# A change to a kernel

A Trainium2 kernel in Tile. Each change is traced through the code before it is run; then its result is given, and at the end why.

## The kernel

This version passes the check below. Parts that the changes do not touch are left out, as marked.

~~~python
from contextlib import ExitStack
import concourse.bass as bass
import concourse.tile as tile
from concourse import mybir
from concourse.bass import ds
from concourse.masks import make_identity
from concourse._compat import with_exitstack
F32 = mybir.dt.float32
I32 = mybir.dt.int32
BF16 = mybir.dt.bfloat16
F8 = mybir.dt.float8e4
AF = mybir.ActivationFunctionType
# ... lines 13 to 17 left out
E = 212500
P = 128
T = (N + P - 1) // P
# ... lines 21 to 30 left out
NG = (U + GS - 1) // GS
# ... lines 32 to 42 left out
EP = max((U * (T - 1) + U + WF) * P + 1, CP * P)
GT = 7
XW = D + H
# ... lines 46 to 51 left out
def gnn_kernel(ctx, tc, a, out):
# ... lines 53 to 108 left out
    def psum(shape, tag, name):
        pool, banks = ps_now
        return pool.tile(shape, F32, tag=tag, name=name, bufs=banks[tag])
# ... lines 112 to 169 left out
    with tc.tile_pool(name="edges", bufs=1) as ep:
# ... lines 171 to 191 left out
        tail = lambda t: t[E:EP, :].rearrange("(p f) o -> p (f o)", p=1)
        SY.dma_start(tail(src_e), pad)
        SY.dma_start(tail(ew_e), pad)
# ... lines 195 to 198 left out
        SY.dma_start(tail(dst_e), pad2)
# ... lines 200 to 203 left out
        pf = psum([P, P], "mm", "pf")
# ... lines 205 to 208 left out
    with tc.If(r_unsorted > 0):
        sort_edges(tc, a, dram, psum, ident, None, src_e, ew_e, dst_e)
# ... lines 211 to 254 left out
    def chunks(out, x, on):
        o = out.rearrange("p (r b) -> p r b", b=RC)
        for b0 in range(0, RC, 4):
            n = min(4, RC - b0)
            px = psum([P, 4, P], "b", "px")
# ... lines 260 to 283 left out
    def prepared(wp):
# ... lines 285 to 296 left out
        before = dst_e[RC * P - 1:RC * P, :]
# ... lines 298 to 342 left out
        p2 = psum([P, P], "mm", "p2")
# ... lines 344 to 352 left out
        at = wp.tile([1, T], F32, name="at")
        V.scalar_tensor_tensor(at, flag, -float(2 * T), ord_, op0=ALU.mult, op1=ALU.add)
        V.tensor_scalar_add(at, at, float(2 * T - 1))
        yield
        pfl = psum([P, P], "mm", "pfl")
        PE.matmul(pfl[:, :T], ones[0:1, :], flag, start=True, stop=True)
        p3 = psum([P, P], "mm", "p3")
        PE.transpose(p3[:T, 0:1], at, ident[0:1, 0:1])
# ... lines 361 to 393 left out
    def before_gat1(dp, t0, x):
        at = slice(t0, t0 + GT)
        st = dp.tile([P, GT, V.BN_STATS_DIM], F32, name="st")
# ... lines 397 to 403 left out
        rs = RS[:, at]
# ... lines 405 to 407 left out
        V.scalar_tensor_tensor(NM[:, at], mv[:, :, 0], -1.0, rs, op0=ALU.mult, op1=ALU.mult)
        yield
        pm = psum([P, 512], "h", "pm")[:, :GT * (HID + 2)].rearrange("p (t c) -> p t c", t=GT)
        for j0, n in ((0, 4), (4, GT - 4)):
# ... lines 412 to 417 left out
            pt = psum([P, 4, P], "t", "pt")
# ... lines 419 to 430 left out
        V.tensor_copy(AM[:, at, :], pm[:, :, HID:])
        yield
        V.tensor_copy(r[:, :, HID + 1:], AM[:, at, 0:1])
# ... lines 434 to 448 left out
        gens, live, more, turn = iter(gens), [], True, 0
# ... lines 450 to 459 left out
    with tc.manual_schedule(), tc.tile_pool(name="prepared", bufs=1) as wp, \
            tc.tile_pool(name="before", bufs=3) as dp:
# ... lines 462 to 465 left out
        with tc.tile_pool(name="fold", bufs=1) as fp:
            for wx, rows_, cols, n in ((w1x, P, HID, "1"), (w2x, HID, D, "2")):
                pt = psum([P, P], "mm", "pt")
# ... lines 469 to 471 left out
                pv = psum([P, P], "mm", "pv")
                PE.matmul(pv[:rows_, :2], wt, avs[n], start=True, stop=True)
                V.tensor_copy(wx[:, cols:cols + 2], pv[:rows_, :2])
            pt = psum([P, P], "mm", "pt")
# ... lines 476 to 478 left out
            pv = psum([P, P], "mm", "pv")
            PE.matmul(pv, wt, wo, start=True, stop=True)
            V.tensor_add(wres, pv, ident)
            pv = psum([P, P], "mm", "pv")
# ... lines 483 to 490 left out
    with tc.tile_pool(name="prep", bufs=1) as pp:
        n_over = nc.values_load(NOV[0:1, 0:1], min_val=0, max_val=T)
        with tc.For_i(0, n_over) as i:
# ... lines 494 to 503 left out
            r0 = lower(pp, first, tg, P, "pa")
# ... lines 505 to 508 left out
            V.tensor_sub(dg, r1, r0)
            V.tensor_copy(ROWG[:, ds(t, 1)], r0)
            V.tensor_copy(DEGG[:, ds(t, 1)], dg)
            pt = psum([P, P], "mm", "pt")
# ... lines 513 to 520 left out
    def w_(shape, name, bufs=None):
        return work.tile(shape, F32, name=name, bufs=bufs)
    def norm(src, rs, nm):
        st = w_([P, V.BN_STATS_DIM], "st")
# ... lines 525 to 550 left out
    def transposed(src, cols=D):
        pt = psum([P, 512], "mm", "pt")
# ... lines 553 to 569 left out
    def gat_begin(t, hT, wx, c, table):
        pm = psum([P, 512], "mm", "pm")
# ... lines 572 to 604 left out
    def after_gat2(t, r, x):
# ... lines 606 to 612 left out
        pm = psum([P, 512], "mm", "pm")
# ... lines 614 to 632 left out
    def after_attn(t, r, x):
# ... lines 634 to 642 left out
        pt = psum([P, 512], "mm", "pt")
# ... lines 644 to 649 left out
        po = psum([P, 512], "mm", "po")[:, :D]
# ... lines 651 to 659 left out
        pt = psum([P, 512], "mm", "pt")
# ... lines 661 to 665 left out
        pf = psum([P, FF // P, P], "mm", "pf")
# ... lines 667 to 673 left out
        p2 = psum([P, 512], "mm", "p2")[:, :D]
# ... lines 675 to 688 left out
        pm = psum([P, 512], "mm", "pm")
# ... lines 690 to 694 left out
    def after_max(t, r, x):
        yield
        hT = yield from transposed(act_norm(t, x))
        pm = psum([P, 512], "mm", "pm")
# ... lines 699 to 708 left out
        ph = psum([P, 512], "mm", "ph")
# ... lines 710 to 715 left out
        pu = psum([P, 512], "mm", "pu")
# ... lines 717 to 740 left out
    def listed(table, c, begin, chunk, wid, ew=False, dt=F32):
        with tc.tile_pool(name="loop", bufs=1) as lp, tc.tile_pool(name="edge", bufs=1) as ed:
            acc = lp.tile([P, XW], F32, name="l_acc")
# ... lines 744 to 749 left out
            at = lp.tile([P, 1], F32, name="l_at")
# ... lines 751 to 753 left out
            st = {"acc": acc, "m": m, "s": s, "ad": adt, "q": qt, "q3": q3, "h": hr, "deg": deg, "ed": ed,
                  "res": res}
            n_over = nc.values_load(NOV[0:1, 0:1], min_val=0, max_val=T)
            with tc.For_i(0, n_over) as i:
# ... lines 758 to 760 left out
                V.tensor_copy(at, ROWG[:, ds(t, 1)])
                V.tensor_copy(deg, DEGG[:, ds(t, 1)])
                V.tensor_copy(rem, deg)
                with tc.For_i(0, n):
                    pos = lp.tile([P, K], F32, name="l_pos")
                    V.tensor_scalar(pos, jslot, at, float(E - 1), op0=ALU.add, op1=ALU.min)
# ... lines 767 to 790 left out
                    V.tensor_scalar_add(at, at, float(K))
# ... lines 792 to 794 left out
    def gat_listed(table, c):
        def begin(t, st):
            h, m, s, acc, ad, res = (st[k] for k in ("h", "m", "s", "acc", "ad", "res"))
            SY.dma_start(h[:, :c + 2], table[ds(t * P, P), :])
            V.tensor_copy(ad, AD[:, ds(t, 1)])
            V.tensor_copy(acc[:, :c], h[:, :c])
            V.memset(s[:, 0:1], 1.0)
            V.tensor_copy(m[:, 0:1], MX[:, ds(t, 1)])
            def end():
                V.tensor_copy(res[:, :c], acc[:, :c])
                V.tensor_copy(res[:, c:c + 1], s[:, 0:1])
            return end
        def chunk(g, mk, ng, st):
            m, s, acc, ad, ed = (st["m"][:, 0:1], st["s"][:, 0:1], st["acc"][:, :c], st["ad"],
# ... lines 809 to 819 left out
            ex = ed.tile([P, K], F32, name="ex")
# ... lines 821 to 830 left out
            V.scalar_tensor_tensor(acc, acc, corr, red[:, :c], op0=ALU.mult, op1=ALU.add)
        listed(table, c + 2, begin, chunk, c + 1)
    def attn_listed():
        def begin(t, st):
            SY.dma_start(st["q3"], tq[ds(t * P, P), :])
            joined(st["q"], st["q3"], D)
            V.memset(st["acc"], 0.0)
            V.memset(st["m"], -BIG)
            def end():
                V.tensor_copy(st["res"], st["acc"])
            return end
        def chunk(g, mk, ng, st):
            m, acc, q, ed = st["m"], st["acc"], st["q"], st["ed"]
# ... lines 844 to 863 left out
            a3 = acc.rearrange("p (h d) -> p h d", h=H)
            V.tensor_mul(a3, a3, corr.unsqueeze(2).to_broadcast([P, H, HV]))
            V.tensor_add(acc, acc, red)
        listed(tkv, D + XW, begin, chunk, XW)
    def plain_listed(table, c, init, ew, chunk):
        def begin(t, st):
            V.memset(st["acc"], init)
            def end():
                V.tensor_copy(st["res"][:, :D], st["acc"][:, :D])
# ... lines 873 to 876 left out
        listed(table, c, begin, whole, D + 1, ew=ew)
    def max_chunk(g, mk, ng, st):
        acc, ew, ed = st["acc"][:, :D], st["ew"], st["ed"]
        for j in range(K):
            V.scalar_tensor_tensor(g[:, j, :], st["ww"], ew[:, j:j + 1], g[:, j, :],
                                   op0=ALU.mult, op1=ALU.add)
        V.tensor_add(g, g, ng.unsqueeze(2).to_broadcast([P, K, D]))
        red = ed.tile([P, D], F32, name="red")
        V.reduce_max(red, over_slots(g), AX.X)
        V.tensor_max(acc, acc, red)
    def sum_chunk(g, mk, ng, st):
        acc, ed = st["acc"][:, :D], st["ed"]
        V.tensor_mul(g, g, mk.unsqueeze(2).to_broadcast([P, K, D]))
        red = ed.tile([P, D], F32, name="red")
        V.reduce_sum(red, over_slots(g), AX.X)
        V.tensor_add(acc, acc, red)
    def chunks_of(u):
        return min(U, CH - u * U)
    def groups_of(u):
        n = chunks_of(u)
        return [(c, min(GS, n - c)) for c in range(0, n, GS)]
    def by4(tag, name):
        return psum([P, 512], tag, name).rearrange("p (j e) -> p j e", e=P)
    def one_hot(out, pm):
        S.activation(out, pm[:, :out.shape[1], :], AF.Relu, scale=-1.0, bias=ones[:, 0:1],
                     saturate=False)
    def per_node(f, c, n):
        pm = by4("pm", "pm_st")
        PE.matmul(pm[:, :n, :].rearrange("p j e -> p (j e)"), NF, f[:, c * P:(c + n) * P],
                  start=True, stop=True)
        return pm
    def per_edge(f, c, n):
        pm = by4("pm", "pm_se")
        for j in range(n):
            PE.matmul(pm[:, j, :], f[:, (c + j) * P:(c + j + 1) * P], NF, start=True, stop=True)
        return pm
    RG = 4
    RU = RG * NG
    def last_rows(pool):
        tn_i = pool.tile([T, 1], I32, name="tn_i", bufs=1)
        V.tensor_scalar(tn_i, nid_i[:T, 0:1], -P, None, op0=ALU.mult)
        tn1 = pool.tile([T, 1], F32, name="tn1", bufs=1)
        V.tensor_copy(tn1, tn_i)
        yield
        n = 4 * P
        o1 = pool.tile([T, n], BF16, name="lo1", bufs=1)
        V.memset(o1, 1.0)
        for c0 in range(0, EW, n):
            n = min(n, EW - c0)
            rd_ = pool.tile([T, 4 * P + 1], F32, name="lrd")
            k = max(0, WB * P - c0)
            if k:
                V.memset(rd_[0:1, :k], -1.0)
            if k < n + 1:
                e0 = c0 + k - WB * P
                SY.dma_start(rd_[0:1, k:n + 1],
                             dst_e[e0:e0 + n + 1 - k, :].rearrange("(p f) o -> p (f o)", p=1))
            at1 = dst_e[(U - WB) * P + c0:(U - WB) * P + c0 + 1, :]
            SY.dma_start(rd_[1:, :n + 1],
                         bass.AP(at1.tensor, at1.offset, [[U * P, T - 1], [1, n + 1]]))
            for i in range(4):
                yield
            lst = pool.tile([T, 4 * P], F32, name="lst")[:, :n]
            V.tensor_tensor(lst, rd_[:, 1:n + 1], rd_[:, :n], ALU.not_equal)
            yield
            dl = pool.tile([T, 4 * P], F32, name="ldl")[:, :n]
            V.tensor_scalar(dl, rd_[:, :n], tn1, FAR, op0=ALU.add, op1=ALU.min)
            yield
            V.tensor_scalar(dl, dl, -1.0, -FAR, op0=ALU.max, op1=ALU.add)
            yield
            V.tensor_tensor(dl, dl, lst, ALU.mult)
            yield
            V.tensor_scalar_add(dl, dl, FAR)
            yield
            xb = pool.tile([T, 4 * P], BF16, name="lxb")[:, :n]
            S.copy(xb, dl)
            hi, lo = yield from square(pool, dl, [T, n], f"lq{n}")
            for k, y in enumerate((o1[:, :n], o1[:, :n], xb, hi, lo)):
                SY.dma_start(last_d[:, k, c0:c0 + n], y)
            yield
# ... lines 957 to 968 stand in the diff
            yield
        def x_load(self, t):
            if self.source is not None:
                self.x[t] = features(self.source, t, self.width)
            yield
        def gather(self, u, i):
            c, n = groups_of(u)[i]
            g = self.pool.tile([P, GS, self.wid], self.dt, name="g", bufs=self.bufs)
            for j in range(n):
                k = u * U + c + j
                GP.indirect_dma_start(
                    out=g[:, j, :], out_offset=None, in_=self.table,
                    in_offset=bass.IndirectOffsetOnAxis(ap=IDX[:, k:k + 1], axis=0))
            self.gs[u, i] = g
            yield
        def one_hots(self, u, name):
            return self.pool.tile([P, VW, P], F8, name=name)
        def node_hots(self, u):
            st = self.one_hots(u, "st")
            SY.dma_start(st.rearrange("p w n -> p (w n)"), st_d[u])
            return st
        def tile_load(self, t):
            if self.made:
                se = self.se[t] = self.one_hots(t, "se")
                SY.dma_start(se.rearrange("p w n -> p (w n)"), se_d[t])
            else:
                f = self.fa[t] = self.pool.tile([5, EW], BF16, name="fa")
                SY.dma_start(f, self.feats[t])
            yield
        def batches(self, t):
            ws = [w for w in range(VW) if 0 <= t * U + w - WB < CH]
            return [ws[i:i + 4] for i in range(0, len(ws), 4)]
# ... lines 1001 to 1008 stand in the diff
            elif b == 0:
                self.se[t] = self.one_hots(t, "se")
                if t in (0, T - 1):
                    V.memset(self.se[t], 0.0)
            if not self.made:
                pm = per_edge(self.fa[t], ws[0], len(ws))
            yield
            if not self.whole:
                se = self.se[t][:, at, :]
            if self.made:
                S.copy(se, self.se[t][:, at, :])
            else:
                one_hot(se, pm)
            if not self.whole and b == n - 1:
                SY.dma_start(se_d[t], self.se[t].rearrange("p w n -> p (w n)"))
            yield
            for j, w in enumerate(ws):
                x, i = self.rhs[t * U + w - WB]
                m = x.shape[2]
                PE.matmul(acc[:, :m], se[:, j, :], x[:, i, :], start=(b == 0 and j == 0),
# ... lines 1029 to 1035 stand in the diff
            r = yield from self.result(t, acc)
            yield
            yield from post(t, r, self.x.pop(t, None))
        def listed_too(self, t, r):
            w = self.wids
            V.copy_predicated(r[:, :w], FLAG[:, t:t + 1].to_broadcast([P, w]), self.gt[:, :w])
        def summed(self, acc, w):
            r = self.pool.tile([P, XW], F32, name="r")
            if self.whole:
                S.copy(r[:, :w], acc[:, :w])
                yield
            else:
                r3 = self.pool.tile([P, 2, XW], F32, name="r3")
                S.copy(r3[:, :, :w], acc[:, w:3 * w].rearrange("p (i c) -> p i c", i=2))
                yield
                V.tensor_add(r[:, :w], acc[:, :w], r3[:, 0, :w])
                V.tensor_add(r[:, :w], r[:, :w], r3[:, 1, :w])
            return r
    def edge_pass(name, table, wid, dt, wids, work_of, post, extra=()):
        nonlocal ps_now
        w = work_of
        with tc.tile_pool(name=name, bufs=2) as pool, \
                tc.tile_pool(name="ps_" + name, bufs=1, space=PSUM) as pp, tc.manual_schedule():
            ps_now, w.pool, w.table, w.wid, w.dt, w.wids = (pp, w.banks), pool, table, wid, dt, wids
            cal = {}
            def at(r, rank, g):
                cal.setdefault(r, []).append((rank, g))
# ... lines 1063 to 1079 stand in the diff
                at(rt + RU - 4, 1, w.ends(u, post))
            for g in extra:
                at(0, 1, g(pool))
            live, r = [], min(cal)
            while live or cal:
                live += cal.pop(r, [])
                live.sort(key=lambda g: g[0])
                live = [g for g in live if next(g[1], live) is not live]
                r += 1
    def nodes_of(pool, u):
        f = pool.tile([5, EW], BF16, name="fe", bufs=2)
        SY.dma_start(f[:, :U * P], feat_d[u, :, WB * P:(WB + U) * P])
        if u > 0:
            SY.dma_start(f[:, U * P:(U + WF) * P], feat_d[u - 1, :, (WB + U) * P:])
        if u + 1 < T:
            SY.dma_start(f[:, (U + WF) * P:], feat_d[u + 1, :, :WB * P])
        return f
    def spread(u, f, sts, c, n, each):
        todo = [(u, c, c, n)]
        if u > 0 and c < WF:
            todo.append((u - 1, c, U + c, min(n, WF - c)))
        lo = max(c, U - WB)
        if u + 1 < T and lo < c + n:
            todo.append((u + 1, lo, U + WF + lo - (U - WB), c + n - lo))
        pm = {}
        lag = 0 if f is None else 2
        for i in range(len(todo) + lag):
            if i >= lag:
                t, c0, at, m = todo[i - lag]
                for j in range(m):
                    each(c0 + j, t, sts[:, at + j, :], i == lag and j == 0,
                         i == len(todo) + lag - 1 and j == m - 1)
            if lag and 1 <= i <= len(todo):
                _, _, at, m = todo[i - 1]
                one_hot(sts[:, at:at + m, :], pm[i - 1])
            if lag and i < len(todo):
                pm[i] = per_node(f, todo[i][2], todo[i][3])
            if lag or i == len(todo) - 1:
                yield
    def edges_of(pool, u, k, h):
        g = -(-U // k)
        n = pool.tile([g * h, (k + 2) * P + 1], BF16, name="n0")
        d = first_d[0, u * U * P:u * U * P + 1]
        SY.dma_start(n, bass.AP(d.tensor, d.offset,
                                [[k * P, g], [0, h], [1, (k + 2) * P + 1]]))
        return n
    def logits(pool, k, h, u):
        g = -(-U // k)
        lg = pool.tile([P, k, g + 2, h], F32, name="lg", bufs=4)
        n = chunks_of(u)
        if n < U:
            V.memset(lg, 0.0)
        else:
            for c in range(U, g * k + 1):
                V.memset(lg[:, c % k, 1 + c // k, :], 0.0)
        if u == 0:
            V.memset(lg[:, k - 1, 0, :], 0.0)
        return lg
    def neighbours(lgs, u, k):
        lg = lgs[u]
        if u > 0:
            S.copy(lg[:, k - 1, 0, :], lgs[u - 1][:, (U - 1) % k, 1 + (U - 1) // k, :])
        if u + 1 < T:
            S.copy(lg[:, U % k, 1 + U // k, :], lgs[u + 1][:, 0, 1, :])
    def node_max(pool, lg, n0, k, h, pb):
        g = -(-U // k)
        r, w = g * h, (k + 2) * P
        fw = pool.tile([r, w], F32, name="fw")
        todo = None
        def forward():
            s0, n, lt = todo
            V.tensor_tensor_scan(fw[:, s0 * P:(s0 + n) * P], n0[:, s0 * P:(s0 + n) * P],
                                 lt[:r, :n, :].rearrange("p j e -> p (j e)"),
                                 fw[:, s0 * P - 1:s0 * P] if s0 else 0.0,
                                 op0=ALU.add, op1=ALU.max)
        for s0 in range(0, k + 2, 4):
            n = min(4, k + 2 - s0)
            if todo:
                forward()
            lt = by4("pm", "lt")
            for s in range(s0, s0 + n):
                g0 = (s - 1) // k + 1
                PE.transpose(lt[:r, s - s0, :],
                             lg[:, (s - 1) % k, g0:g0 + g, :].rearrange("p g h -> p (g h)"), ident)
            todo = s0, n, lt
            yield
        forward()
        yield
        bw = pool.tile([r, w - P], F32, name="bw")
        V.tensor_tensor_scan(bw[:, ::-1], n0[:, P + 1:w + 1][:, ::-1], fw[:, P:][:, ::-1], 0.0,
                             op0=ALU.add, op1=ALU.max)
        yield
        pb = pb[:, :k * r].rearrange("p (s r) -> p s r", s=k)
        for s in range(k):
            PE.transpose(pb[:, s, :], bw[:, s * P:(s + 1) * P], ident[:r, :r])
        yield
        return pb.rearrange("p s (g h) -> p s g h", g=g)
    def split_in_place(out, x, w):
        a, b, c = (out[..., i * w:(i + 1) * w] for i in range(3))
        S.copy(a, x)
        yield
        V.tensor_tensor(x, x, a, ALU.subtract)
        S.copy(b, x)
        yield
        V.tensor_tensor(c, x, b, ALU.subtract)
    class gat(Pass):
        chain_at, e2_at, tile_at = RU + 5, range(RU + 13, 2 * RU + 1, 2), 2 * RU
        def __init__(self, c, source=None):
# ... lines 1188 to 1193 stand in the diff
        def load(self, u):
            if self.made:
                self.f[u] = None
                self.st[u] = self.node_hots(u)
            else:
                self.f[u] = nodes_of(self.pool, u)
            yield
        def load2(self, u):
            self.n0[u] = edges_of(self.pool, u, 1, 1)
            yield
        def e1(self, u, i):
            pool, c = self.pool, self.c
            if i == 0:
                self.lg[u] = logits(pool, 1, 1, u)
                self.ex = psum([P, 512], "ex", "ex")
                if not self.made:
                    self.st[u] = self.one_hots(u, "st")
                    if u in (0, T - 1):
                        V.memset(self.st[u], 0.0)
            lg, ex = self.lg[u], self.ex
            last = chunks_of(u) - 1
            c0, n = groups_of(u)[i]
            def each(k, t, st, first, stop):
                PE.matmul(ex[:, 6 * k:6 * k + 6], st,
                          ADX[:, t, :, :].rearrange("p s v -> p (s v)"),
                          start=(first and c0 == 0), stop=(stop and c0 + n - 1 == last))
            yield from spread(u, self.f[u], self.st[u], c0, n, each)
            S.copy(lg[:, 0, 1 + c0:1 + c0 + n, :], self.gs[u, i][:, :n, c + 1:c + 2])
            if c0 + n - 1 == last:
                if not self.made:
                    SY.dma_start(st_d[u], self.st[u].rearrange("p w n -> p (w n)"))
                am = self.am[u] = pool.tile([P, U, 2], F32, name="am", bufs=3)
                n = last + 1
                V.tensor_reduce(am[:, :n, :],
                                ex[:, :6 * n].rearrange("p (c s v) -> p c v s", s=3, v=2),
                                AX.X, ALU.add)
            yield
        def chain(self, u):
            pool, c = self.pool, self.c
            n = chunks_of(u)
            am, lg = self.am[u], self.lg[u]
            neighbours(self.lg, u, 1)
            yield
            ps_ = psum([P, 512], "ex", "pbx")
            pb = yield from node_max(pool, lg, self.n0[u], 1, 1, ps_)
            ml = pool.tile([P, 2, U], F32, name="ml")
            V.tensor_tensor(ml[:, 0, :n], am[:, :n, 0], pb[:, 0, :n, 0], ALU.add)
            V.tensor_tensor(ml[:, 1, :n], am[:, :n, 0], lg[:, 0, 1:1 + n, 0], ALU.add)
            V.scalar_tensor_tensor(ml[:, :, :n], ml[:, :, :n], 0.2, ml[:, :, :n],
                                   op0=ALU.mult, op1=ALU.max)
            V.tensor_max(ml[:, 0, :n], ml[:, 0, :n], am[:, :n, 1])
            d = pool.tile([P, 2, U], F32, name="d")
            V.tensor_tensor(d[:, 0, :n], ml[:, 1, :n], ml[:, 0, :n], ALU.subtract)
            V.tensor_tensor(d[:, 1, :n], am[:, :n, 1], ml[:, 0, :n], ALU.subtract)
            p = self.p[u] = ps_[:, 256:256 + 2 * U].rearrange("p (i c) -> p i c", i=2)
            S.activation(p[:, :, :n], d[:, :, :n], AF.Exp)
            yield
            lo = self.lo[u] = pool.tile([P, U, 2], F32, name="lo")
            fi = FIRST[:, u * U:u * U + n]
            V.tensor_mul(lo[:, :n, 0], p[:, 1, :n], fi)
            S.copy(lo[:, :n, 1], fi)
            yield
        def e2(self, u, i):
            pool, c, w = self.pool, self.c, self.w
            c0, m = groups_of(u)[i]
            if self.whole:
                xs = pool.tile([P, GS, w], F32, name="xf", bufs=14)
                x = xs[:, :m, :]
            else:
                x = psum([P, 512], "x", "x")[:, :m * w].rearrange("p (j c) -> p j c", c=w)
            V.tensor_mul(x[:, :, :c + 1], self.gs[u, i][:, :m, :c + 1],
                         self.p[u][:, 0, c0:c0 + m].unsqueeze(2).to_broadcast([P, m, c + 1]))
            if self.whole:
                S.copy(x[:, :, c + 1:], self.lo[u][:, c0:c0 + m, :])
            else:
                yield
                S.copy(x[:, :, c + 1:], self.lo[u][:, c0:c0 + m, :])
                xs = pool.tile([P, GS, 3 * w], BF16, name="xs", bufs=12)
                yield from split_in_place(xs[:, :m, :], x, w)
            for j in range(m):
                self.rhs[u * U + c0 + j] = xs, j
            yield
        def tile_load(self, t):
            yield from super().tile_load(t)
            hs = self.hs[t] = self.pool.tile([P, self.c + 2], F32, name="hs_", bufs=3)
            SY.dma_start(hs, self.table[rows(t), :])
            yield
        def result(self, t, acc):
            pool, c, w = self.pool, self.c, self.w
            r = yield from self.summed(acc, w)
            corr = pool.tile([P, 1], F32, name="corr")
            V.tensor_sub(corr, r[:, c + 1:c + 2], r[:, c + 2:c + 3])
            V.tensor_scalar_add(corr, corr, 1.0)
            V.scalar_tensor_tensor(r[:, :c + 1], self.hs[t][:, :c + 1], corr, r[:, :c + 1],
                                   op0=ALU.mult, op1=ALU.add)
            self.listed_too(t, r)
            return r
    class attn(Pass):
# ... lines 1292 to 1297 stand in the diff
            self.lg, self.q, self.p = {}, {}, {}
        def load(self, u):
            self.st[u] = self.node_hots(u)
            for t in (u, u + 1):
                if t < T and t not in self.q:
                    self.q[t] = self.pool.tile([P, 3 * D], BF16, name="q", bufs=5)
                    SY.dma_start(self.q[t], tq[rows(t), :])
            yield
        def load2(self, u):
            self.n0[u] = edges_of(self.pool, u, 3, H)
            yield
        def e1(self, u, i):
            pool = self.pool
            if i == 0:
                self.lg[u] = logits(pool, 3, H, u)
            lg = self.lg[u]
            c0, n = groups_of(u)[i]
            qe = []
            def each(k, t, st, first, stop):
                if first:
                    qe.append(by4("qe", "qe"))
                for s in range(3):
                    PE.matmul(qe[0][:, k - c0, :], st, self.q[t][:, s * D:(s + 1) * D],
                              start=(first and s == 0), stop=(stop and s == 2))
            yield from spread(u, None, self.st[u], c0, n, each)
            k = self.gs[u, i][:, :n, 0:D]
            V.tensor_mul(k, qe[0][:, :n, :], k)
            V.reduce_sum(lg[:, :n, 1 + i, :], k.rearrange("p k (h d) -> p k h d", h=H), AX.X)
            yield
        def chain(self, u):
            pool = self.pool
            lg = self.lg[u]
            neighbours(self.lg, u, 3)
            yield
            ps_ = psum([P, 512], "ex", "pbx")
            pb = yield from node_max(pool, lg, self.n0[u], 3, H, ps_)
            g = -(-U // 3)
            d = pool.tile([P, 3, g, H], F32, name="d")
            V.tensor_tensor(d, lg[:, :, 1:g + 1, :], pb, ALU.subtract)
            p = self.p[u] = ps_[:, 256:256 + 3 * g * H].rearrange("p (g s h) -> p g s h", s=3, h=H)
            S.activation(p, d.rearrange("p s g h -> p g s h"), AF.Exp)
            yield
        def e2(self, u, i):
            pool = self.pool
            c0, m = groups_of(u)[i]
            v = self.gs[u, i][:, :m, D:].rearrange("p k (h d) -> p k h d", h=H)
            pi = self.p[u][:, i, :m, :].unsqueeze(3).to_broadcast([P, m, H, HV])
            xs = pool.tile([P, GS, XW], F32, name="xf", bufs=14)
            V.tensor_mul(xs[:, :m, :].rearrange("p k (h d) -> p k h d", h=H), v, pi)
            for j in range(m):
                self.rhs[u * U + c0 + j] = xs, j
            yield
        def result(self, t, acc):
            r = yield from self.summed(acc, XW)
            self.listed_too(t, r)
# ... lines 1353 to 1359 stand in the diff
            self.prev, self.w, self.fm = 0.0, {}, {}
        def load(self, u):
            pool = self.pool
            e0, n = u * U * P, chunks_of(u) * P
            w = self.w[u] = pool.tile([9, U * P], BF16, name="w", bufs=3)
            for i in range(3):
                SY.dma_start(w[3 * i:3 * i + 3, :n], ewf_d[:, e0:e0 + n])
            n0 = self.n0[u] = pool.tile([P, U * P], BF16, name="n0", bufs=3)
            SY.dma_start(n0[:, :n], first_d[0, P + e0:P + e0 + n].partition_broadcast(P))
            yield
        def e1(self, u, i):
            pool = self.pool
            c0, m = groups_of(u)[i]
            cols = slice(c0 * P, (c0 + m) * P)
            g = self.gs[u, i]
            pg = psum([P, 512], "pg", "pg")[:, :m * P]
            for j in range(m):
                PE.matmul(pg[:, j * P:(j + 1) * P], g[:, j, :], ident, is_transpose=True,
                          start=(j == 0), stop=False)
            PE.matmul(pg, WW, self.w[u][:, cols], start=False, stop=True)
            yield
            fm = pool.tile([P, GS, P], F32, name="fm", bufs=4)
            V.tensor_tensor_scan(fm[:, :m, :].rearrange("p j e -> p (j e)"), self.n0[u][:, cols],
                                 pg, self.prev, op0=ALU.add, op1=ALU.max)
            self.prev = fm[:, m - 1, P - 1:P]
            yield
            pt = by4("x", "pt_f")
            for j in range(m):
                PE.transpose(pt[:, j, :], fm[:, j, :], ident)
            yield
            ft = pool.tile([P, GS, D + 1], F32, name="xf", bufs=12)
            V.memset(ft[:, :, D:], 1.0)
            S.copy(ft[:, :m, :D], pt[:, :m, :])
            for j in range(m):
                self.rhs[u * U + c0 + j] = ft, j
            yield
        def result(self, t, acc):
            r = yield from self.summed(acc, D + 1)
            self.listed_too(t, r)
# ... lines 1399 to 1405 stand in the diff
        def e1(self, u, i):
            c0, m = groups_of(u)[i]
            for j in range(m):
                self.rhs[u * U + c0 + j] = self.gs[u, i], j
            yield
    gat_listed(t1, HID)
    edge_pass("gat1", t1, HID + 2, F32, HID + 1, gat(HID), after_gat1, [last_rows])
    gat_listed(t2, D)
    edge_pass("gat2", t2, D + 2, F32, D + 1, gat(D, a["x"]), after_gat2)
    attn_listed()
    edge_pass("attn", tkv, D + XW, F32, XW, attn(), after_attn)
    with tc.tile_pool(name="wwp", bufs=1) as wp:
        ww = wp.tile([P, D], F32, name="ww")
        SY.dma_start(ww, a["L2_gnn_Wm"][2 * D, :].partition_broadcast(P))
        def with_ww(g, mk, ng, st):
            st["ww"] = ww
            max_chunk(g, mk, ng, st)
        plain_listed(ts_, D, -BIG, True, with_ww)
    edge_pass("max", ts_, D, F32, D + 1, maximum(), after_max)
    plain_listed(th, D + 1, 0.0, False, sum_chunk)
    edge_pass("sum", th, D + 1, F32, D + 1, total(), after_sum)
def sort_edges(tc, a, dram, psum, ident, tri, src_e, ew_e, dst_e):
    nc = tc.nc
    V, S, G, PE, SY = nc.vector, nc.scalar, nc.gpsimd, nc.tensor, nc.sync
    B = SP_
    cnt_d = dram.tile([NP, 1], F32, name="cnt_d")
    start_d = dram.tile([NP, 1], F32, name="start_d")
    rank_d = dram.tile([E, 1], F32, name="rank_d")
    def at(ix):
        return bass.IndirectOffsetOnAxis(ap=ix[:, 0:1], axis=0)
    def col(ap, e, n):
        return ap[ds(e, n)].rearrange("(p o) -> p o", o=1)
    with tc.tile_pool(name="sort", bufs=1) as sp:
        low = sp.tile([B, B], F32, name="low")
        V.memset(low, 1.0)
        G.affine_select(out=low, in_=low, compare_op=ALU.is_gt, fill=0.0, base=0,
                        pattern=[[-1, B]], channel_multiplier=1)
        zero = sp.tile([P, T], F32, name="zero")
        V.memset(zero, 0.0)
        SY.dma_start(cnt_d.rearrange("(p t) o -> p (t o)", p=P), zero)
        with tc.For_i(0, E, B) as e:
            dc = sp.tile([B, 1], I32, name="dc")
            SY.dma_start(dc, col(a["dst"], e, B))
            dr = sp.tile([B, B], I32, name="dr")
            SY.dma_start(dr, a["dst"][ds(e, B)].partition_broadcast(B))
            dcf = sp.tile([B, 1], F32, name="dcf")
            V.tensor_copy(dcf, dc)
            same = sp.tile([B, B], F32, name="same")
            V.tensor_scalar(same, dr, dcf, None, op0=ALU.is_equal)
            tot = sp.tile([B, 1], F32, name="tot")
            V.reduce_sum(tot, same, AX.X)
            V.tensor_mul(same, same, low)
            rk = sp.tile([B, 1], F32, name="rk")
            V.reduce_sum(rk, same, AX.X)
            c0 = sp.tile([B, 1], F32, name="c0")
            G.indirect_dma_start(out=c0, out_offset=None, in_=cnt_d, in_offset=at(dc))
            last = sp.tile([B, 1], F32, name="last")
            V.scalar_tensor_tensor(last, rk, 1.0, tot, op0=ALU.add, op1=ALU.is_lt)
            V.scalar_tensor_tensor(last, last, float(NP), dcf, op0=ALU.mult, op1=ALU.add)
            to = sp.tile([B, 1], I32, name="to")
            V.tensor_copy(to, last)
            V.tensor_add(rk, rk, c0)
            V.tensor_add(tot, tot, c0)
            SY.dma_start(rank_d[ds(e, B), :], rk)
            G.indirect_dma_start(out=cnt_d, out_offset=at(to), in_=tot, in_offset=None,
                                 bounds_check=NP - 1, oob_is_err=False)
        cnt = sp.tile([P, T], F32, name="cnt")
        SY.dma_start(cnt, cnt_d.rearrange("(p t) o -> p (t o)", p=P))
        run = sp.tile([P, T], F32, name="run")
        V.tensor_tensor_scan(run, cnt, zero, 0.0, op0=ALU.add, op1=ALU.add)
        pt = psum([P, P], "mm", "pt")
        PE.transpose(pt[:1, :], run[:, T - 1:T], ident)
        tots = sp.tile([1, P], F32, name="tots")
        V.tensor_copy(tots, pt[:1, :])
        zrow = sp.tile([1, P], F32, name="zrow")
        V.memset(zrow, 0.0)
        runs = sp.tile([1, P], F32, name="runs")
        V.tensor_tensor_scan(runs, tots, zrow, 0.0, op0=ALU.add, op1=ALU.add)
        V.tensor_sub(runs, runs, tots)
        pb = psum([P, P], "mm", "pb")
# ... lines 1486 to 1491 left out
        with tc.For_i(0, E, B) as e:
# ... lines 1493 to 1501 left out
            G.indirect_dma_start(out=s0, out_offset=None, in_=start_d, in_offset=at(dc))
# ... lines 1503 to 1508 left out
            for dst, val in ((dst_e, dcf), (src_e, scf), (ew_e, wc)):
                G.indirect_dma_start(out=dst, out_offset=at(to), in_=val, in_offset=None,
# ... lines 1511 to 1536 left out
~~~

## The check

Each version is built for the chip and then run in the instruction-level simulator with its race detector on. The run must end, and the outputs must be finite and agree with the reference within bounds. A version can fail by a data race, a semaphore race, a deadlock, NaN or inf, wrong values, a read of memory that it has not written, or a refusal by the build. The simulator fills memory that was never written with NaN and refuses most reads of bytes that still belong to an earlier tile. Tile gives a tile its slot at its first write; tiles of one tag take their slots in the order in which the code first writes them, while other ready work may be reordered; a deadlock over slots is found when the kernel is built. The race detector takes semaphore waits and drains, with what follows from them, as order. Queue order serves between TensorE's matmuls and transposes, except in the row-tile case below; on another engine it does not order a compute instruction's write after an earlier compute instruction's read, whatever the distance. It also counts as data races, when nothing orders them, two engines on one PSUM bank and 32-partition quadrant, reads included; two matmuls from different row tiles of one tiling mode into one bank and quadrant; and two Pool instructions in which different Q7 cores both read or both write the same 16 partitions, the cores being counted from each operand's start partition. A wait on an engine's compute instruction covers its earlier compute instructions. Most reads of SBUF or PSUM bytes last written under another tensor's name are refused, padding included.

## Change 1, to the kernel above

~~~diff
--- before.py
+++ after.py
@@ -957,12 +957,13 @@
     class Pass:
         feats, bufs = feat_d, 18
         chain_at, e2_at, tile_at = None, None, None
+        tail, e2_last = (0, 0, 0), None
         banks = {}
         source, width = None, D
         made, whole = True, True
         def __init__(self):
             self.rhs, self.gs, self.f, self.fa, self.x, self.n0 = {}, {}, {}, {}, {}, {}
-            self.st, self.se = {}, {}
+            self.st, self.se, self.acc = {}, {}, {}
         def load(self, u):
             yield
         def load2(self, u):
@@ -1001,8 +1002,8 @@
         def batch(self, t, b, n):
             ws = self.batches(t)[b]
             if b == 0:
-                self.acc = psum([P, 512], "acc", "acc")
-            acc = self.acc
+                self.acc[t] = psum([P, 512], "acc", "acc")
+            acc = self.acc[t]
             at = slice(ws[0], ws[-1] + 1)
             if self.whole:
                 se = self.pool.tile([P, 4, P], F32, name="sef", bufs=3)[:, :len(ws), :]
@@ -1029,7 +1030,7 @@
                           stop=(b == n - 1 and j == len(ws) - 1))
             yield
         def ends(self, t, post):
-            acc = self.acc
+            acc = self.acc.pop(t)
             gt = self.pool.tile([P, XW], F32, name="gt")
             SY.dma_start(gt[:, :self.wids], gen_d[rows(t), :self.wids])
             self.gt = gt
@@ -1063,17 +1064,20 @@
             for u in range(T):
                 r0 = u * RU
                 at(r0 - RU, 0, w.load(u))
-                at(r0 + RU - 4, 0, w.load2(u))
+                at(r0 + RU - 4 - w.tail[0] * (u == T - 1), 0, w.load2(u))
                 for i, _ in enumerate(groups_of(u)):
                     at(r0 - RU + i * RG, 0, w.gather(u, i))
                     at(r0 + i * RG, 5, w.e1(u, i))
                     if w.e2_at is not None:
-                        at(r0 + w.e2_at[i], 4, w.e2(u, i))
+                        e2_at = w.e2_at if u < T - 2 else w.e2_last or w.e2_at
+                        at(r0 + e2_at[i] - w.tail[0] * (u == T - 1), 4, w.e2(u, i))
                 if w.chain_at is not None:
-                    at(r0 + w.chain_at, 3, w.chain(u))
+                    at(r0 + w.chain_at - w.tail[0] * (u == T - 1), 3, w.chain(u))
                 n = len(w.batches(u))
                 rt = r0 + w.tile_at
-                at(rt - RU, 0, w.tile_load(u))
+                loads = rt - RU
+                rt -= w.tail[1] * (u == T - 2) + w.tail[2] * (u == T - 1)
+                at(min(loads, rt + RU - 9 - 3 * (n - 1) - 2), 0, w.tile_load(u))
                 at(rt, 0, w.x_load(u))
                 for b in range(n):
                     at(rt + RU - 9 - 3 * (n - 1 - b), 2, w.batch(u, b, n))
@@ -1188,6 +1192,7 @@
             super().__init__()
             self.c, self.w, self.source, self.made = c, c + 3, source, source is not None
             self.whole = self.made
+            self.tail = (15, 11, 32) if self.made else (13, 7, 16)
             self.banks = {"pm": 2, "acc": 2, "ex": 2, "mm": 2} if self.made else \
                 {"pm": 2, "x": 2, "acc": 1, "ex": 2, "mm": 1}
             self.lg, self.am, self.p, self.lo, self.hs = {}, {}, {}, {}, {}
@@ -1292,6 +1297,7 @@
         bufs, source, width = 17, x2d, 2 * D
         chain_at, tile_at = RU + 7, 2 * RU + 2
         e2_at = [RU + 15 + r for r in (0, 2, 4, 6, 7, 11)]
+        tail, e2_last = (11, 12, 29), range(RU + 15, RU + 21)
         banks = {"pm": 1, "acc": 2, "ex": 1, "qe": 2, "mm": 2}
         def __init__(self):
             super().__init__()
@@ -1353,7 +1359,7 @@
             return r
     class maximum(Pass):
         feats, bufs, source, made = last_d, 20, xd, False
-        tile_at = 12
+        tile_at, tail = 12, (0, 0, 8)
         banks = {"pm": 1, "x": 2, "acc": 1, "pg": 2, "mm": 2}
         def __init__(self):
             super().__init__()
@@ -1399,7 +1405,7 @@
             return r
     class total(maximum):
         bufs, made = 24, True
-        tile_at = 10
+        tile_at, tail = 10, (0, 0, 0)
         banks = {"acc": 2, "mm": 2}
         def load(self, u):
             yield
~~~

### Trace

**1. Hunks in order.**
- `Pass`: adds `tail = (0, 0, 0)`, `e2_last = None`, and a dict `self.acc`.
- `batch` and `ends`: the PSUM tile of tag `acc` is stored per tile `t`; `ends` pops it.
- `edge_pass`: rounds of `load2`, `chain`, `e2`, `tile_load`, `x_load`, `batch`, `ends` move earlier for u = T-1, and some for T-2.
- `gat`: tail (15, 11, 32) if made, else (13, 7, 16). `attn`: (11, 12, 29) with a closer `e2_last`. `maximum`: (0, 0, 8). `total`: zeros.

No instruction, shape or operand is new; only the order changes.

**2. Constants.** `attn.e2_at` has six entries and `pi` indexes the group with `s=3`, so GS = 3, NG = 6, RU = 24. E = 212500 gives CH = 1661, if CH counts 128-edge chunks. N is not printed; 212500 = 17 × 12500 suggests U = 17, T = 98, so the last u has 12 chunks and 4 groups. In the passing gat1, `rhs` of e2(t+1, 0) is set in round 64 and of group 1 in 66, while the last batch's matmuls run in 65, so WF is at most 3. With six batches the fifth runs in 62 and may need no chunk of t+1, so WB is at least 3. Take WB = 3 and n = 6 for a full tile, n = 4 for T-1. Below, rounds count from r0 of u = T-1.

**3. gat1, chain of T-1 before its inputs?** e1(T-1, 3) starts at 12. With lag 2 and one `todo` entry it yields in 12, 13, 14 and writes `lg` and `am` in 15. Chain starts at 29 - 13 = 16. `neighbours` needs no u+1 because of `if u + 1 < T`. `p` is written in 21 and `lo` in 22; e2 runs at 24, 26, 28, 30. `load2` at 7 precedes the scan at 18, and the two `n0` slots then hold T-2 (used until 8) and T-1. All inputs exist.

**4. gat1, tag `ex`, two slots.** pbx(T-2) is first written in 9 and read by e2(T-2, 5) in 23. ex(T-1) is written from 2 and read last in 15. pbx(T-1) is first written by the transposes in 20, into the slot of ex(T-1). At most two are alive.

**5. gat1, `rhs` keys.** Matmuls of T-2 come in 19, 22, 25, 28, 31, 34. e2(T-2, i) starts at 13 + 2i and sets `rhs` three rounds later: 16, 18, 20, 22, 24, 26. Batch 1 needs chunks up to 4 (18), batch 3 up to 12 (24), batch 4 chunk 16 (26), batch 5 T-1's chunks 0 to 2 (27). T-1's matmuls come in 40, 43, 46, 49, after 33. Every key exists.

**6. gat1, `"acc": 1`: does T-2 start while T-3 still holds the bank?** ends(T-3) is at -48 + 68 = 20; `S.copy(r3...)` reads acc in 20 and `V.tensor_add(r[:, :w], acc[:, :w], ...)` in 21. T-2's first matmul into its acc is in 19. So TensorE waits for a Vector instruction written later. Could that instruction need TensorE work behind the wait? Vector work between is the chain's backward scan in 19 (its `lt` transposes were in 17) and e2's products and subtractions, which need `p`, gathered rows, `x` slots and, for the subtractions, ScalarE's copies. The chain's pb transposes are issued in 20 behind the wait, but Vector reads them in 21 at rank 3, after the rank 1 add. The one_hot of batch 1 follows in 21 at rank 2. xs slots, 12 of them, fall back to groups of T-4, already consumed. T-4's post would be 22 rounds old; its length is left out. On printed lines this is a stall and no cycle. The dict keeps `ends` on the proper tile: batch(T-2, 0) in 17 no longer replaces the handle that ends(T-3) takes in 20.

**7. gat1, T-1 on that bank.** ends(T-2) is at 37, its add in 38, T-1's first matmul in 40. In order.

**8. gat2.** e1 has lag 0, so e1(T-1, 3) closes in 13; chain is at 14, `p` in 19, `lo` in 20, e2 in 22, 24, 26, 28. T-2's matmuls are in 15, 18, 21, 24, 27, 30 against e2 in 13, 15, 17, 19, 21, 23. Batch 1 needs group 1 (15), batch 3 group 4 (21), batch 4 group 5 (23), batch 5 T-1's group 0 (22). T-1's matmuls are in 24, 27, 30, 33; batch 0 needs T-2's group 5 (23) and its own group 0 (22); batch 2 needs group 2 (26). Two acc slots: T-3's is read in 20, before T-1's first write in 24. `tile_load` for T-1 is min(24, 20) = 20, before batch 0 in 22; the se slot of T-3 was last read in 16.

**9. `self.gt` is one attribute; can ends(T-1) replace it too early?** In gat2 ends(T-2) is at 33 and ends(T-1) at 36. `summed` yields once, so `listed_too` reads `self.gt` in 34. The gap of three rounds is enough. In attn the gap is seven.

**10. sef, three slots, in gat2.** T-2 and T-1 both run batches in 22, 25 and 28; each writes one round later and multiplies a round after that. Two are alive.

**11. attn.** chain(T-1) is at 20, `p` in 26, e2 in 28 to 31. pbx has one slot: T-2's is read until 20, T-1's first write is in 25. T-2's e2 runs in 15 to 20, after `p` in 13, and its matmuls in 16, 19, 22, 25, 28, 31. Is batch 4 in 28 too early for T-1's group 0, set in 28 at the later rank? Its ws 16 to 19 end at chunk 16 with WB = 3, so only batch 5 needs it. T-1's matmuls in 29, 32, 35, 38 follow 28 to 31. acc: T-3's is read in 22, T-1's first write is in 29. Slots of `xf` reach back 14 allocations, to T-4's group 4 for T-1's first; T-3 consumed that in 4.

**12. maximum.** T-1's matmuls are in 12, 15, 18, 21; `rhs` is set in 3, 7, 11, 15. The single acc of T-2 is read in 8. `total` keeps its old rounds.

**13. x and posts.** x(T-1) in gat2 is loaded at 16 while x(T-3), used from 22, is alive: three at once. In attn x(T-1) at 21 precedes T-3's post at 24. The slot count in `features` is left out, as are the work pool's and the posts' bodies. Two slots with the load on the sync queue would put ends(T-3)'s `gt` load behind a blocked load, and the queue would lock. No printed line shows that count.

**14. Weighing.** No data order is left to chance, since Tile supplies the semaphores, and every Python key is set before use. The remaining risk is a slot deadlock at build, over x or the closely spaced posts. The riskiest new access is T-2's first acc matmul in gat1, closed by `V.tensor_add(r[:, :w], acc[:, :w], r3[:, 0, :w])` needing nothing behind it. A pass is expected, with a deadlock as the alternative.

Verdict before the run: it passes the check (chance of passing: 73 in 100).

### Result

The version passed the check. It also gave the right result on a Trainium2 chip.

## Why change 1 passed

A near version deadlocked:

~~~text
DeadlockException: Deadlock detected!
Tile pbx_84061 (needed by I-84108, InstMatmult from kernel.py::1177) is waiting for a slot of tag 'ex' of pool 'ps_attn' (bufs=1); all of that tag's slots are held by pbx_83972.
If the tiles on a line above must be live at the same time, raise bufs= for their tag or give some of them another tag.
  line 1538, in kernel: with tile.TileContext(nc) as tc:
~~~

From that version to this one:

~~~diff
--- before.py
+++ after.py
@@ -958,5 +958,5 @@
         feats, bufs = feat_d, 18
         chain_at, e2_at, tile_at = None, None, None
-        tail = 0, 0, 0
+        tail, e2_last = (0, 0, 0), None
         banks = {}
         source, width = None, D
@@ -1070,5 +1070,6 @@
                     at(r0 + i * RG, 5, w.e1(u, i))
                     if w.e2_at is not None:
-                        at(r0 + w.e2_at[i] - w.tail[0] * (u == T - 1), 4, w.e2(u, i))
+                        e2_at = w.e2_at if u < T - 2 else w.e2_last or w.e2_at
+                        at(r0 + e2_at[i] - w.tail[0] * (u == T - 1), 4, w.e2(u, i))
                 if w.chain_at is not None:
                     at(r0 + w.chain_at - w.tail[0] * (u == T - 1), 3, w.chain(u))
@@ -1297,5 +1298,5 @@
         chain_at, tile_at = RU + 7, 2 * RU + 2
         e2_at = [RU + 15 + r for r in (0, 2, 4, 6, 7, 11)]
-        tail = 17, 11, 31
+        tail, e2_last = (11, 12, 29), range(RU + 15, RU + 21)
         banks = {"pm": 1, "acc": 2, "ex": 1, "qe": 2, "mm": 2}
         def __init__(self):
~~~

In `attn` the tag `ex` has one bank (`"ex": 1`), and `pbx` holds both the result of the transposes and `p`, which e2 reads. So the pbx of u = T-1 needs the bank that e2 of T-2 still reads.

Rounds from r0 of T-1, with RU = 24. The chain runs at 24 + 7 - 11 = 20. Its transposes `PE.transpose(pb[:, s, :], ...)` come five rounds later, in 25, and `V.tensor_tensor(d, lg[:, :, 1:g + 1, :], pb, ALU.subtract)` in 26. `range(RU + 15, RU + 21)` puts the six e2 of T-2 in 15 to 20, so the bank is free.

The near version had tail 17 and the old `e2_at`. Its chain ran at 14, the transposes in 19 and the subtraction in 20, while e2 of T-2 came in 15, 17, 19, 21, 22 and 26. TensorE waits for the bank, Vector waits in its queue for `pb`, and the reads that free the bank stand behind it. The message names this: a pbx at an `InstMatmult` waits on tag 'ex' of 'ps_attn', bufs=1, held by another pbx. That the pair is T-1 and T-2 is likely.

By these counts both edits are needed: tail 11 alone leaves the last e2 in 26, behind the subtraction (rank 4 after 3), and `e2_last` alone leaves the last e2 in 20, behind it too (not run).

The trace in hindsight. Step 11 decided it: "T-2's is read until 20, T-1's first write is in 25" recounts. It did not name the Vector subtraction in 26, which turns a late read into a cycle; step 14 ranked the gat1 `acc` bank as riskier. Step 2 rested on a guessed U, WB and six batches per full tile; the stall of step 6, first matmul in 19 against the add in 21, depends on that. Steps 6 and 13 left open the posts and the slot count in `features`. The pass settles that neither deadlocks, though not why.

To carry over. When rounds at the end of a software pipeline are pulled forward, recount for each single-bank tag the last reader of the old tile against the first writer of the new one. Then check whether the reader's engine has, ahead of that read, an instruction that needs the new tile.
